# A change to a kernel

A Trainium2 kernel in raw Bass. Each change is traced through the code before it is run; then its result is given, and at the end why.

## The reference

~~~python
import numpy as np
import jax
import jax.numpy as jnp
def _softmax(x, axis=-1):
    return jax.nn.softmax(x, axis=axis)
def _gelu(x):
    return jax.nn.gelu(x, approximate=True)
def _silu(x):
    return jax.nn.silu(x)
def _sigmoid(x):
    return jax.nn.sigmoid(x)
def _layernorm(x, axis=-1, eps=1e-05):
    m = jnp.mean(x, axis=axis, keepdims=True)
    v = jnp.var(x, axis=axis, keepdims=True)
    return (x - m) / jnp.sqrt(v + eps)
def _scatter_add(tgt, idx, src, axis=0):
    return tgt.at[idx].add(src)
def _segment_sum(src, seg, n):
    return jax.ops.segment_sum(src, seg, n)
kernel_name = 'mk_adj_resnorm_d2_adj_r2_5a2d00'
def setup_inputs(seed: int=0):
    np.random.seed(seed)
    _w = jnp.asarray
    def _rec_inputs():
        import jax
        import jax.numpy as jnp
        _gk = jax.random.key(seed)
        x = -0.0003929 + 0.9999 * jax.random.normal(jax.random.fold_in(_gk, 1), (32, 256, 512), jnp.float32)
        _a = jax.random.bernoulli(jax.random.fold_in(_gk, 2), 0.0625, (256, 256))
        _a = jnp.logical_or(_a, jnp.swapaxes(_a, -1, -2))
        _a = jnp.logical_or(_a, jnp.eye(256, dtype=bool))
        _af = _a.astype(jnp.float32)
        _af = _af * jax.random.uniform(jax.random.fold_in(_gk, 3), (256, 256), jnp.float32, 0.05, 0.198159)
        adj = _af
        return (x, adj)
    x, adj = _rec_inputs()
    def _L0_gnn_setup():
        import jax, jax.numpy as jnp
        import numpy as np
        NEG_SLOPE = 0.01
        key = jax.random.key(seed)
        k1, k2, k3, k4, k5 = jax.random.split(key, 5)
        B, C, N, O = (32, 256, 512, 256)
        x = jax.random.normal(k1, (B, C, N), dtype=jnp.float32)
        wq = jax.random.normal(k2, (C,), dtype=jnp.float32) * (1.0 / np.sqrt(C))
        wk = jax.random.normal(k3, (C,), dtype=jnp.float32) * (1.0 / np.sqrt(C))
        wm = jax.random.normal(k4, (O, C), dtype=jnp.float32) * (1.0 / np.sqrt(C))
        bm = jax.random.normal(k5, (O,), dtype=jnp.float32) * 0.01
        return {'x': x, 'wq': wq, 'wk': wk, 'wm': wm, 'bm': bm}
    _L0_gnn_all = _L0_gnn_setup()
    _L0_gnn_in = {k: v for k, v in _L0_gnn_all.items() if k in ('wq', 'wk', 'bm')}
    del _L0_gnn_all
    def _L1_gnn_setup():
        import jax, jax.numpy as jnp
        import numpy as np
        EPS = 1e-08
        def _row_stochastic_causal(A, causal_mask):
            A = A * causal_mask
            deg = jnp.maximum(A.sum(axis=-1, keepdims=True), EPS)
            return A / deg
        key = jax.random.key(seed)
        k = jax.random.split(key, 5)
        B, N, D = (4, 1024, 512)
        s = 1.0 / np.sqrt(D)
        h = jax.random.normal(k[0], (B, N, D), dtype=jnp.float32)
        W_lang = jax.random.normal(k[1], (D, D), dtype=jnp.float32) * s
        W_grav = jax.random.normal(k[2], (D, D), dtype=jnp.float32) * s
        W_V = jax.random.normal(k[3], (D, D), dtype=jnp.float32) * s
        W_O = jax.random.normal(k[4], (D, D), dtype=jnp.float32) * s
        causal_mask = jnp.tril(jnp.ones((N, N), dtype=jnp.float32))
        gate_logit = jnp.zeros((), jnp.float32)
        log_sigma = jnp.zeros((), jnp.float32)
        return {'h': h, 'causal_mask': causal_mask, 'W_lang': W_lang, 'W_grav': W_grav, 'W_V': W_V, 'W_O': W_O, 'gate_logit': gate_logit, 'log_sigma': log_sigma}
    _L1_gnn_all = _L1_gnn_setup()
    _L1_gnn_in = {k: v for k, v in _L1_gnn_all.items() if k in ('W_lang', 'W_grav', 'W_V', 'W_O', 'gate_logit', 'log_sigma')}
    del _L1_gnn_all
    return {'x': x, 'adj': adj, 'L0_gnn_wq': _L0_gnn_in['wq'], 'L0_gnn_wk': _L0_gnn_in['wk'], 'L0_gnn_bm': _L0_gnn_in['bm'], 'L1_gnn_W_lang': _L1_gnn_in['W_lang'], 'L1_gnn_W_grav': _L1_gnn_in['W_grav'], 'L1_gnn_W_V': _L1_gnn_in['W_V'], 'L1_gnn_W_O': _L1_gnn_in['W_O'], 'L1_gnn_gate_logit': _L1_gnn_in['gate_logit'], 'L1_gnn_log_sigma': _L1_gnn_in['log_sigma']}
def reference(x, adj, L0_gnn_wq, L0_gnn_wk, L0_gnn_bm, L1_gnn_W_lang, L1_gnn_W_grav, L1_gnn_W_V, L1_gnn_W_O, L1_gnn_gate_logit, L1_gnn_log_sigma):
    import jax
    import jax.numpy as jnp
    def _L0_gnn_ref(x, wq, wk, wm, bm):
        import jax, jax.numpy as jnp
        import numpy as np
        NEG_SLOPE = 0.01
        q = jnp.einsum('c,bcn->bn', wq, x)
        k = jnp.einsum('c,bcn->bn', wk, x)
        scores = q[:, None, :] + k[:, :, None]
        scores = jnp.where(scores > 0, scores, NEG_SLOPE * scores)
        att = jax.nn.softmax(scores, axis=-1)
        agg = jnp.einsum('bcn,bmn->bcm', x, att)
        out = jnp.einsum('oc,bcm->bom', wm, agg) + bm[None, :, None]
        return jax.nn.relu(out)
    def _L1_gnn_ref(h, causal_mask, W_lang, W_grav, W_V, W_O, gate_logit, log_sigma):
        import jax, jax.numpy as jnp
        import numpy as np
        EPS = 1e-08
        def _row_stochastic_causal(A, causal_mask):
            A = A * causal_mask
            deg = jnp.maximum(A.sum(axis=-1, keepdims=True), EPS)
            return A / deg
        z_l = jnp.einsum('bnd,ed->bne', h, W_lang)
        z_g = jnp.einsum('bnd,ed->bne', h, W_grav)
        v = jnp.einsum('bnd,ed->bne', h, W_V)
        N = h.shape[-2]
        not_eye = 1.0 - jnp.eye(N, dtype=h.dtype)
        zn = z_l / jnp.maximum(jnp.linalg.norm(z_l, axis=-1, keepdims=True), EPS)
        A_l = jnp.maximum(jnp.einsum('bnd,bmd->bnm', zn, zn), 0.0) * not_eye
        sq = jnp.sum(z_g * z_g, axis=-1, keepdims=True)
        d2 = jnp.maximum(sq + jnp.swapaxes(sq, -1, -2) - 2.0 * jnp.einsum('bnd,bmd->bnm', z_g, z_g), 0.0)
        sigma = jnp.exp(log_sigma)
        A_g = jnp.exp(-d2 / (2.0 * sigma * sigma)) * not_eye
        K_l = _row_stochastic_causal(A_l, causal_mask)
        K_g = _row_stochastic_causal(A_g, causal_mask)
        w_l = jax.nn.sigmoid(gate_logit)
        K = w_l * K_l + (1.0 - w_l) * K_g
        out = jnp.einsum('bnm,bmd->bnd', K, v)
        return jnp.einsum('bnd,ed->bne', out, W_O)
    x = _layernorm(x + _L0_gnn_ref(x, L0_gnn_wq, L0_gnn_wk, adj, L0_gnn_bm), axis=-1)
    x = _layernorm(x + _L1_gnn_ref(x, adj, L1_gnn_W_lang, L1_gnn_W_grav, L1_gnn_W_V, L1_gnn_W_O, L1_gnn_gate_logit, L1_gnn_log_sigma), axis=-1)
    return x
_drawn_inputs = setup_inputs
def setup_inputs(seed=0):
    import zlib
    import numpy as np
    out = dict(_drawn_inputs(seed))
    spreads = {}
    factors = {'L0_gnn_wq': 6.186, 'L0_gnn_wk': 5.607, 'L0_gnn_bm': 200.0}
    for name, (base, spread) in spreads.items():
        noise = np.random.default_rng([zlib.crc32(name.encode()), seed]).standard_normal(out[name].shape)
        drawn = base * np.exp(spread * noise) if base else spread * noise
        out[name] = jnp.asarray(drawn.astype(out[name].dtype))
    for name, factor in factors.items():
        out[name] = (out[name] * factor).astype(out[name].dtype)
    return out
~~~

## The kernel

This version passes the check below. Parts that the changes do not touch are left out, as marked.

~~~python
from contextlib import ExitStack
import concourse.bass as bass
from concourse import mybir
F32 = mybir.dt.float32
F16 = mybir.dt.float16
ALU = mybir.AluOpType
ACT = mybir.ActivationFunctionType
AX = mybir.AxisListType
RMAX = bass.bass_isa.ReduceOp.max
P = 128
LN_EPS = 1e-5
DEG_EPS = 1e-8
NORM_EPS2 = 1e-16
SLOPE = 0.01
TOP = 4.0
LN256 = 5.545177444479562
# ... lines 17 to 26 stand in the diff
    x_v = x.rearrange("(t j) (c p) n -> t p j c n", j=2, p=P)
    out_v = out.rearrange("(t j) (c p) n -> t j p c n", j=2, p=P)
    with ExitStack() as ctx:
        def sb(name, shape, dt=F32):
            return ctx.enter_context(nc.sbuf_tensor(name, [P, *shape], dt))
        def sem(name):
            return ctx.enter_context(nc.semaphore(name))
        ident = sb("ident", [P])
        ones = sb("ones", [P])
        ident16, ones16 = sb("ident16", [P], F16), sb("ones16", [P], F16)
        neg16 = sb("neg16", [P], F16)
        mask = sb("mask", [OC, O])
# ... lines 39 to 46 stand in the diff
        qk_raw = sb("qk_raw", [CC, 2])
        knobs = sb("knobs", [2])
# ... lines 49 to 54 stand in the diff
        tiny = sb("tiny", [8])
        eps = sb("eps", [4])
        turn_q, turn_y, turn_o = sb("turn_q", [2]), sb("turn_y", [1]), sb("turn_o", [1])
        x_in = sb("x_in", [2, CC, N])
        x_res = sb("x_res", [2, CC, N])
        x_hi, x_lo = sb("x_hi", [2, CC, N], F16), sb("x_lo", [2, CC, N], F16)
        xw_hi, xw_lo = sb("xw_hi", [2, NC, OW], F16), sb("xw_lo", [2, NC, OW], F16)
# ... lines 62 to 77 left out
        ht_hi, ht_lo = sb("ht_hi", [DC, 2 * O], F16), sb("ht_lo", [DC, 2 * O], F16)
        z_hi, z_lo = sb("z_hi", [2 * DC, 2 * O], F16), sb("z_lo", [2 * DC, 2 * O], F16)
# ... lines 80 to 82 left out
        sq_g, sq_ghi, sq_glo = sb("sq_g", [4]), sb("sq_ghi", [4], F16), sb("sq_glo", [4], F16)
        diag_ghi, diag_glo = sb("diag_ghi", [2, O], F16), sb("diag_glo", [2, O], F16)
        diag_r = sb("diag_r", [4, P])
        a_l, a_g = sb("a_l", [2, OC, O]), sb("a_g", [2, OC, O])
# ... lines 87 to 91 left out
        o_var, o_rstd = sb("o_var", [2 * OC]), sb("o_rstd", [2 * OC])
        wl_raw = agg_t[:].rearrange("p j c n -> p (j c n)").rearrange("p (c n) -> p c n", c=DC)
        wg_raw, wv_raw, wo_raw = y[:], o[:], h[:]
# ... lines 95 to 109 stand in the diff
        s = {n: sem(n) for n in names}
        block = ctx.enter_context(nc.Block())
# ... lines 112 to 120 left out
        def _(sp):
            sp.dma_start(adjT_raw, adjT.rearrange("(c p) o -> p c o", p=P)).then_inc(s["small_loaded"], 16)
            sp.dma_start(qk_raw[:], wqk).then_inc(s["small_loaded"], 16)
            sp.dma_start(bias_m[:], bm).then_inc(s["small_loaded"], 16)
            sp.dma_start(knobs[:, 0:1], gate).then_inc(s["small_loaded"], 16)
            sp.dma_start(knobs[:, 1:2], sigma).then_inc(s["small_loaded"], 16)
# ... lines 127 to 133 stand in the diff
                    wait(sp, s["x_lo_done"], 2 * r)
# ... lines 135 to 142 stand in the diff
                if l1:
                    for j in range(2):
                        sp.wait_ge(s["normed"], 2 * p + j + 1)
                        sp.dma_start(out_v[p, j], o[:, 2 * j:2 * j + 2, :]).then_inc(s["stored"], 16)
# ... lines 147 to 149 left out
        def _(pe):
            def product(dst, parts, skip=False, first=True):
                n = len(parts)
                for i, (ah, al, bh, bl) in enumerate(parts):
                    pe.matmul(dst, ah, bh, start=(i == 0 and first), stop=False, skip_group_check=skip)
# ... lines 155 to 167 stand in the diff
                q, r = p + 1, p + 2
                def k_rows():
                    pe.wait_ge(s["dk_done"], q + 1)
                    for j, b in ((0, 7), (1, 4)):
                        pe.wait_ge(s["xw_lo_done"], 8 * q + 8)
                        n = slice(j * NC, (j + 1) * NC)
                        pe.matmul(bank[b][:], ones16[:], dk_hi[:, n, :].rearrange("p a n -> p (a n)"),
                                  start=True, stop=False)
                        pe.matmul(bank[b][:], ones16[:], dk_lo[:, n, :].rearrange("p a n -> p (a n)"),
# ... lines 177 to 198 stand in the diff
                            if l0:
                                pe.wait_ge(s["t_done"], 2 * q + 2)
# ... lines 201 to 214 stand in the diff
                        rows = slice(k * P, (k + 1) * P)
                        pe_last = product(bank[k][:], [(ht_hi[:, d, rows], ht_lo[:, d, rows],
# ... lines 217 to 223 stand in the diff
                            pe.matmul(halves[6 + j][:, c, :], neg16[:], diag_ghi[:, j, :],
                                      start=False, stop=False, skip_group_check=True)
# ... lines 226 to 232 stand in the diff
                    pe.matmul(bank[0][:], ones[:], diag_r[:].rearrange("p a n -> p (a n)"),
                              start=True, stop=True).then_inc(s["r_mm"], 1)
# ... lines 235 to 265 left out
                if l1:
                    for k in range(4):
# ... lines 268 to 270 left out
                            pe.wait_ge(s["v_lo_done"], 4 * p + 4)
# ... lines 272 to 300 stand in the diff
        @block.scalar
        def _(act):
            def split_setup0():
                act.wait_ge(s["scales0"], 1)
                act.activation(wm_hi[:, :, 0:O], adjT_raw, ACT.Copy, scale=scale[:, 0:1]).then_inc(s["wm_hi_done"], 1)
# ... lines 306 to 318 stand in the diff
                def vb_tile(g):
                    j, n = g // NC, g % NC
# ... lines 321 to 336 left out
                for g in range(8 + 3):
# ... lines 338 to 342 left out
                    if l0 and 2 <= g < 10:
# ... lines 344 to 350 stand in the diff
                    for j in range(2):
                        act.wait_ge(s["clamp_done"], 2 * p + j + 1)
                        act.activation(a_g[:, j], a_g[:, j], ACT.Exp, scale=c_grav[:, 0:1]).then_inc(s["exp_done"], 1)
                if l0:
                    for k in range(8):
                        act.wait_ge(s["den_done"], 8 * q + k + 1)
                        act.activation(agg_t[:, k // NC, k % NC, :], bank[(1, 2, 3, 0)[k % 4]][:, 0:O], ACT.Copy,
                                       scale=den_inv[:, k:k + 1]).then_inc(s["agg_done"], 1)
# ... lines 359 to 364 left out
                if l0:
                    wait(act, s["h_done"], 4 * q)
                    for k in range(4):
# ... lines 368 to 390 stand in the diff
            pipeline(act, step)
        @block.vector
        def _(dve):
            def scales(cols, ready, done, count):
                lo, hi = cols
                dve.wait_ge(ready, 1)
                dve.tensor_scalar(unscale[:, lo:hi], top_all[:, lo:hi], 1e-30, 1.0 / TOP, ALU.max, ALU.mult)\
                   .then_inc(s["setup_a"], 1)
                dve.wait_ge(s["setup_a"], count)
                dve.reciprocal(scale[:, lo:hi], unscale[:, lo:hi]).then_inc(done, 1)
# ... lines 401 to 407 stand in the diff
                dve.memset(xw_lo[:, :, :, O:OW], 0.0).then_inc(s["consts_set"], 1)
                dve.memset(shift[:], LN256).then_inc(s["consts_set"], 1)
# ... lines 410 to 420 left out
                dve.scalar_tensor_tensor(out=wm_lo[:, :, O:OW], in0=qk_raw[:], scalar=scale[:, 1:2], in1=wm_hi[:, :, O:OW],
                                         op0=ALU.mult, op1=ALU.subtract).then_inc(s["wqk_lo_done"], 1)
                dve.tensor_scalar(c_u[:], unscale[:, 1:2], 1.0, None, ALU.mult)
# ... lines 424 to 453 stand in the diff
                dve.wait_ge(s["sig_a"], 1)
                dve.tensor_scalar(tiny[:, 6:7], tiny[:, 0:1], 1.0, None, ALU.add).then_inc(s["sig_d"], 1)
                dve.wait_ge(s["sig_d"], 5)
                dve.reciprocal(tiny[:, 7:8], tiny[:, 6:7]).then_inc(s["sig_d"], 1)
                dve.wait_ge(s["sig_d"], 6)
# ... lines 459 to 468 stand in the diff
                dve.wait_ge(s["mask_cut"], 1)
            def step(p, l1, l0, new):
# ... lines 471 to 480 left out
                def xw_lo_tile(k):
                    dve.wait_ge(s["xw_hi_done"], 8 * r + k + 1)
                    dve.tensor_copy(qk[:, k, :], bank[late[k % 4]][:, O:OW])
                    dve.tensor_tensor(xw_lo[:, k // NC, k % NC, 0:O], bank[late[k % 4]][:, 0:O],
                                      xw_hi[:, k // NC, k % NC, 0:O], ALU.subtract).then_inc(s["xw_lo_done"], 1)
# ... lines 486 to 498 left out
                for g in range(8 + 2):
                    if l1 and g < 8:
                        dve.wait_ge(s["z_hi_done"], 8 * p + g + 1)
                        dve.tensor_tensor(z_lo[:, g, :], bank[g % 4][:], z_hi[:, g, :], ALU.subtract)\
                           .then_inc(s["z_lo_done"], 1)
                    if l0 and g == 1:
# ... lines 505 to 510 stand in the diff
                    for j in range(2):
                        dve.tensor_copy(x_hi[:, j], x_in[:, j]).then_inc(s["x_hi_done"], 1)
                if l1:
# ... lines 514 to 521 left out
                    dve.tensor_scalar(sq_lc[:], sq_l[:], c_norm[:, 0:1], None, ALU.max).then_inc(s["sq_lc_done"], 1)
                    for k in range(4):
                        j, c = k // 2, k % 2
                        dve.wait_ge(s["s_mm"], 4 * p + 3 + j)
                        block_ = halves[6 + j][:, c, c * P:(c + 1) * P]
                        last = dve.scalar_tensor_tensor(out=diag_junk[:, 4 + k, :], in0=block_, scalar=0.5,
                                                        in1=ident[:], op0=ALU.mult, op1=ALU.mult,
# ... lines 529 to 537 stand in the diff
                        dve.tensor_scalar(diag_ghi[:, k // 2, rows], ident16[:], sq_ghi[:, k:k + 1], None, ALU.mult)
                    dve.wait_ge(s["sq_glo_done"], p + 1)
                    for k in range(4):
                        rows = slice((k % 2) * P, (k % 2 + 1) * P)
# ... lines 542 to 626 left out
                elif l0:
                    for k in range(8):
                        den(k)
                        split_wvo(k)
# ... lines 631 to 645 stand in the diff
                    dve.tensor_scalar(turn_y[:], y_stat[:, 3, 0:1], 1.0, None, ALU.mult)
# ... lines 647 to 655 left out
                if l0:
                    dve.wait_ge(s["y_rstd_done"], q + 1)
                    dve.wait_ge(s["y_mv_done"], q + 1)
                    wait(dve, s["o_done"], 4 * q)
# ... lines 660 to 676 stand in the diff
                    dve.tensor_copy(k_hi[:], qk[:, :, 1]).then_inc(s["k_hi_done"], 1)
                    dve.wait_ge(s["k_hi_done"], r + 1)
                    dve.tensor_tensor(k_lo[:], qk[:, :, 1], k_hi[:], ALU.subtract).then_inc(s["k_lo_done"], 1)
# ... lines 680 to 686 left out
                    wait(dve, s["uv_done"], r)
                    for j in range(2):
# ... lines 689 to 695 stand in the diff
                        dve.wait_ge(s["o_done"], 4 * p + k + 1)
# ... lines 697 to 712 left out
        def _(pool):
# ... lines 714 to 720 left out
            def largest(cols, ready, done):
                pool.wait_ge(ready, 1)
                pool.partition_all_reduce(top_all[:, cols[0]:cols[1]], top_part[:, cols[0]:cols[1]], P, RMAX)\
                    .then_inc(done, 1)
# ... lines 725 to 728 left out
            def step(p, l1, l0, new):
                q, r = p + 1, p + 2
                if l0:
                    wait(pool, s["ot_mm"], 8 * q)
                    for g in range(8):
                        pool.wait_ge(s["att_hi_done"], 8 * q + g + 1)
# ... lines 735 to 740 stand in the diff
                    pool.tensor_tensor(r_l[:], sq_lc[:], exponent[:], ALU.pow).then_inc(s["r_l_done"], 1)
                if new:
                    if isinstance(p, int) and p == -1:
                        largest((4, 5), s["topv"], s["topv_all"])
                    wait(pool, s["wx_mm"], 8 * r)
                    for j in range(2):
                        pool.wait_ge(s["x_hi_done"], 2 * r + j + 1)
# ... lines 748 to 765 stand in the diff
                    pool.tensor_tensor(o_var[:], o_mv[:, :, 1], eps[:], ALU.add).then_inc(s["o_var_done"], 1)
                    pool.wait_ge(s["o_var_done"], p + 1)
                    wait(pool, s["normed"], 2 * p)
# ... lines 769 to 772 left out
def kernel(**inputs):
# ... lines 774 to 777 left out
    laid = {
        "x": a["x"],
        "adj": a["adj"],
# ... lines 781 to 788 stand in the diff
        "sigma": np.broadcast_to(a["L1_gnn_log_sigma"].reshape(1, 1), (P, 1)),
# ... lines 790 to 800 left out
~~~

## The check

Each version is built for the chip and then run in the instruction-level simulator with its race detector on. The run must end, and the outputs must be finite and agree with the reference within bounds. A version can fail by a data race, a semaphore race, a deadlock, NaN or inf, wrong values, a read of memory that it has not written, or a refusal by the build. The simulator fills memory that was never written with NaN and refuses most reads of bytes that still belong to an earlier tile.

## Change 1, to the kernel above

~~~diff
--- before.py
+++ after.py
@@ -17,10 +17,10 @@
 def wait(engine, semaphore, count):
     if not (isinstance(count, int) and count <= 0):
         engine.wait_ge(semaphore, count)
-def build(nc, x, adj, adjT, wqk, bm, wlT, wgT, wv, woT, gate, sigma, out):
+def build(nc, x, adj, adjT, wqk, bm, wl, wg, wv, woT, gate, sigma, out):
     B, C, N = x.shape
     O = adj.shape[0]
-    D = wlT.shape[0]
+    D = wl.shape[0]
     PAIRS = B // 2
     CC, OC, NC, DC = C // P, O // P, N // P, D // P
     assert C == O == 2 * P and N == D == 4 * P
@@ -39,8 +39,8 @@
         exponent = sb("exponent", [4])
         shift = sb("shift", [1])
         bias_m = sb("bias_m", [OC])
-        wl_hi, wl_lo = sb("wl_hi", [DC, D], F16), sb("wl_lo", [DC, D], F16)
-        wg_hi, wg_lo = sb("wg_hi", [DC, D], F16), sb("wg_lo", [DC, D], F16)
+        ul_hi, ul_lo = sb("ul_hi", [DC, D], F16), sb("ul_lo", [DC, D], F16)
+        ug_hi, ug_lo = sb("ug_hi", [DC, D], F16), sb("ug_lo", [DC, D], F16)
         wvo_hi, wvo_lo = sb("wvo_hi", [DC, D], F16), sb("wvo_lo", [DC, D], F16)
         OW = O + 2
         wm_hi, wm_lo = sb("wm_hi", [CC, OW], F16), sb("wm_lo", [CC, OW], F16)
@@ -49,6 +49,8 @@
         top_part, top_all = sb("top_part", [8]), sb("top_all", [8])
         scale = sb("scale", [8])
         unscale = sb("unscale", [8])
+        half_scale = sb("half_scale", [2])
+        top_gram = sb("top_gram", [2, 3])
         c_u, c_v, c_a, c_b = (sb(n, [1]) for n in ("c_u", "c_v", "c_a", "c_b"))
         c_grav, c_wl, c_wg, c_out = (sb(n, [1]) for n in ("c_grav", "c_wl", "c_wg", "c_out"))
         c_norm = sb("c_norm", [4])
@@ -95,15 +97,18 @@
         adjT_raw = att[:].rearrange("p a n -> p (a n)")[:, 0:CC * O].rearrange("p (c n) -> p c n", c=CC)
         bank = [ctx.enter_context(nc.psum_tensor(f"bank{i}", [P, 512], F32)) for i in range(8)]
         halves = [b[:].rearrange("p (c n) -> p c n", c=2) for b in bank]
+        wvo_bank = (7, 4, 5, 6)
+        gram_rows = (((0, 0, 0), (1, 1, 0), (3, 1, 3 * P), (2, 2, 0)),
+                     ((0, 3, 0), (1, 6, 0), (3, 6, 3 * P), (2, 2, 2 * P)))
         late = (6, 7, 4, 5)
         names = """x_loaded xr_loaded small_loaded wl_loaded wg_loaded wv_loaded wo_loaded mask_loaded stored
-            consts_set mask_cut top0 top0_all top1 top1_all topv topv_all scales0 scales1 scalev setup_a
-            setup_d setup_p wm_hi_done wqk_hi_done wl_hi_done wvo_hi_done wm_lo_done wqk_lo_done wl_lo_done
+            consts_set mask_cut top0 top0_all top_l top_l_all top_g top_g_all topv topv_all scales0 scales_l scales_g scalev half_l half_g gram_mm gram_part u_hi_done u_lo_done setup_a
+            setup_d setup_p wm_hi_done wqk_hi_done wvo_hi_done wm_lo_done wqk_lo_done
             wvo_lo_done wvo_mm sig_a sig_d
             x_hi_done x_lo_done wx_mm xw_hi_done xw_lo_done k_mm k_hi_done k_lo_done dk_done q_part_done q_max_done q_rel_done uv_done
             t_done ab_done vb_done att_done att_hi_done att_lo_done ot_mm den_done agg_done to_mm relu_done
-            y_done y_stat_done y_mv_done y_var_done y_rstd_done h_done ht_mm ht_hi_done ht_lo_done
-            z_mm z_hi_done z_lo_done s_mm sq_l_done sq_lc_done r_l_done sq_g_done sq_ghi_done sq_glo_done diag_g_done diag_r_done g_mm clamp_done
+            y_done y_odd_done y_stat_done y_mv_done y_var_done y_rstd_done h_done ht_mm ht_hi_done ht_lo_done
+            z_mm z_hi_done z_lo_done t_mm tcopy_done s_mm sq_l_done sq_lc_done r_l_done sq_g_done sq_ghi_done sq_glo_done diag_g_done diag_r_done g_mm clamp_done
             exp_done v_mm v_hi_done v_lo_done r_mm mr_done al_done dl_done sl_done ag_done dgr_done sg_done
             kl_done k_done kt_mm kt_hi_done kt_lo_done o_mm o_done o_stat_done o_mv_done o_var_done o_rstd_done
             normed""".split()
@@ -127,7 +132,8 @@
             def step(p, l1, l0, new):
                 q, r = p + 1, p + 2
                 if l0:
-                    wait(sp, s["y_done"], 4 * q)
+                    wait(sp, s["y_done"], 2 * q)
+                    wait(sp, s["y_odd_done"], 2 * q)
                     wait(sp, s["x_loaded"], 16 * (q + 1))
                     sp.dma_start(x_res[:], x_in[:]).then_inc(s["xr_loaded"], 16)
                 if new:
@@ -135,8 +141,8 @@
                     wait(sp, s["xr_loaded"], 16 * r)
                     sp.dma_start(x_in[:], x_v[r]).then_inc(s["x_loaded"], 16)
                 if isinstance(p, int) and p == -2:
-                    sp.dma_start(wl_raw, wlT.rearrange("(c p) e -> p c e", p=P)).then_inc(s["wl_loaded"], 16)
-                    sp.dma_start(wg_raw, wgT.rearrange("(c p) e -> p c e", p=P)).then_inc(s["wg_loaded"], 16)
+                    sp.dma_start(wl_raw, wl.rearrange("(c p) d -> p c d", p=P)).then_inc(s["wl_loaded"], 16)
+                    sp.dma_start(wg_raw, wg.rearrange("(c p) d -> p c d", p=P)).then_inc(s["wg_loaded"], 16)
                     sp.dma_start(wv_raw, wv.rearrange("(c p) d -> p c d", p=P)).then_inc(s["wv_loaded"], 16)
                     sp.dma_start(wo_raw, woT.rearrange("(c p) e -> p c e", p=P)).then_inc(s["wo_loaded"], 16)
                     sp.dma_start(mask[:], adj.rearrange("(c p) m -> p c m", p=P)).then_inc(s["mask_loaded"], 16)
@@ -155,13 +161,29 @@
                     pe.matmul(dst, ah, bl, start=False, stop=False, skip_group_check=skip)
                     last = pe.matmul(dst, al, bh, start=False, stop=(i == n - 1), skip_group_check=skip)
                 return last
+            def gram(kind):
+                raw = (wl_raw, wg_raw)[kind]
+                pe.wait_ge(s[("wl_loaded", "wg_loaded")[kind]], 16)
+                for i, (d, b, col) in enumerate(gram_rows[kind]):
+                    width = D - d * P
+                    if kind == 1 and i == 1:
+                        pe.wait_ge(s["xw_lo_done"], 8)
+                    if kind == 1 and i == 3:
+                        pe.wait_ge(s["u_lo_done"], 1)
+                    for f in range(DC):
+                        last = pe.matmul(bank[b][:, col:col + width], raw[:, f, d * P:(d + 1) * P],
+                                         raw[:, f, d * P:D], start=(f == 0 and i != 2),
+                                         stop=(f == DC - 1), skip_group_check=True)
+                last.then_inc(s["gram_mm"], 1)
             def fuse_weights():
                 pe.wait_ge(s["wv_loaded"], 16)
                 pe.wait_ge(s["wo_loaded"], 16)
                 pe.wait_ge(s["t_done"], 2)
                 for d in range(DC):
+                    if d == DC - 1:
+                        pe.wait_ge(s["u_lo_done"], 2)
                     for f in range(DC):
-                        last = pe.matmul(bank[late[d]][:], wv_raw[:, f, d * P:(d + 1) * P], wo_raw[:, f, :],
+                        last = pe.matmul(bank[wvo_bank[d]][:], wv_raw[:, f, d * P:(d + 1) * P], wo_raw[:, f, :],
                                          start=(f == 0), stop=(f == DC - 1))
                     last.then_inc(s["wvo_mm"], 1)
             def step(p, l1, l0, new):
@@ -177,22 +199,22 @@
                                   start=False, stop=True).then_inc(s["k_mm"], 1)
                 if l0 and not l1:
                     k_rows()
+                    gram(1)
                     fuse_weights()
                 if l1:
                     for g in range(8):
-                        hi, lo = (wl_hi, wl_lo) if g < 4 else (wg_hi, wg_lo)
-                        e = slice((g % 4) * P, (g % 4 + 1) * P)
+                        hi, lo = (ul_hi, ul_lo) if g < 4 else (ug_hi, ug_lo)
+                        block_e = DC - 1 - g % 4
+                        e = slice(block_e * P, (block_e + 1) * P)
                         if g == 0:
-                            if isinstance(p, int) and p == 0:
-                                pe.wait_ge(s["wl_lo_done"], 2)
                             pe.wait_ge(s["ht_lo_done"], 4 * p + 4)
                         if g >= 4:
                             pe.wait_ge(s["z_lo_done"], 8 * p + g - 3)
                         product(bank[g % 4][:], [(hi[:, d, e], lo[:, d, e], ht_hi[:, d, :], ht_lo[:, d, :])
-                                                 for d in range(DC)]).then_inc(s["z_mm"], 1)
+                                                 for d in range(block_e + 1)]).then_inc(s["z_mm"], 1)
                         if g == 1 and l0:
                             k_rows()
-                    for k in range(4):
+                    def t_product(k):
                         kind, j = k // 2, k % 2
                         pe.wait_ge(s["z_lo_done"], 8 * p + 4 * kind + 4)
                         if k == 0:
@@ -201,14 +223,30 @@
                                 pe.wait_ge(s["xw_lo_done"], 8 * q + 8)
                             else:
                                 pe.wait_ge(s["o_done"], 4 * p)
+                        cols = slice(j * O, (j + 1) * O)
                         for c in range(OC):
                             rows = slice(j * O + c * P, j * O + (c + 1) * P)
-                            cols = slice(j * O, (j + 1) * O)
                             last = product(halves[4 + k][:, c, :],
                                            [(z_hi[:, 4 * kind + e, rows], z_lo[:, 4 * kind + e, rows],
-                                             z_hi[:, 4 * kind + e, cols], z_lo[:, 4 * kind + e, cols])
+                                             ht_hi[:, e, cols], ht_lo[:, e, cols])
                                             for e in range(DC)], skip=True, first=(c == 0))
+                        last.then_inc(s["t_mm"], 1)
+                    def add_transposed(k):
+                        kind, j = k // 2, k % 2
+                        t_copy = (a_l, a_g)[kind]
+                        pe.wait_ge(s["tcopy_done"], 4 * p + k + 1)
+                        for c in range(OC):
+                            for m in range(OC):
+                                last = pe.matmul(halves[4 + k][:, c, m * P:(m + 1) * P],
+                                                 t_copy[:, j, m, c * P:(c + 1) * P], ident[:],
+                                                 start=False, stop=True, skip_group_check=True)
                         last.then_inc(s["s_mm"], 1)
+                    t_product(0)
+                    t_product(1)
+                    t_product(2)
+                    add_transposed(0)
+                    add_transposed(1)
+                    t_product(3)
                     if isinstance(p, int) and p == 0:
                         pe.wait_ge(s["wvo_lo_done"], 4)
                     def v_product(k):
@@ -217,7 +255,10 @@
                                                         wvo_hi[:, d, :], wvo_lo[:, d, :]) for d in range(DC)])
                         pe_last.then_inc(s["v_mm"], 1)
                     v_product(0)
+                    add_transposed(2)
+                    add_transposed(3)
                     v_product(1)
+                    v_product(2)
                     for j in range(2):
                         pe.wait_ge(s["diag_g_done"], 2 * p + j + 1)
                         for c in range(OC):
@@ -226,7 +267,6 @@
                             last = pe.matmul(halves[6 + j][:, c, :], neg16[:], diag_glo[:, j, :],
                                              start=False, stop=True, skip_group_check=True)
                         last.then_inc(s["g_mm"], 1)
-                    v_product(2)
                     v_product(3)
                     pe.wait_ge(s["diag_r_done"], p + 1)
                     pe.wait_ge(s["v_lo_done"], 4 * p + 1)
@@ -272,29 +312,36 @@
                         product(bank[late[k]][:], [(kt_hi[:, j, m, c], kt_lo[:, j, m, c],
                                                       v_hi[:, 2 * j + m, :], v_lo[:, 2 * j + m, :])
                                                      for m in range(OC)]).then_inc(s["o_mm"], 1)
+                def wx_product(k):
+                    j, n = k // NC, slice((k % NC) * P, (k % NC + 1) * P)
+                    if isinstance(p, int) and p == -1 and k < 4:
+                        pe.wait_ge(s["wvo_lo_done"], 4)
+                    if k % 4 == 0:
+                        pe.wait_ge(s["x_lo_done"], 2 * r + j + 1)
+                    if k < 4:
+                        wait(pe, s["o_done"], 4 * p + k + 1)
+                    else:
+                        pe.wait_ge(s["xw_lo_done"], 8 * r + k - 3)
+                    product(bank[late[k % 4]][:, 0:OW],
+                            [(x_hi[:, j, c, n], x_lo[:, j, c, n], wm_hi[:, c, :], wm_lo[:, c, :])
+                             for c in range(CC)]).then_inc(s["wx_mm"], 1)
                 if new:
                     if isinstance(p, int) and p == -2:
                         pe.wait_ge(s["wm_lo_done"], 1)
                         pe.wait_ge(s["wqk_lo_done"], 1)
-                    for k in range(8):
-                        j, n = k // NC, slice((k % NC) * P, (k % NC + 1) * P)
-                        if isinstance(p, int) and p == -1 and k < 4:
-                            pe.wait_ge(s["wvo_lo_done"], k + 1)
-                        if k % 4 == 0:
-                            pe.wait_ge(s["x_lo_done"], 2 * r + j + 1)
-                        if k < 4:
-                            wait(pe, s["o_done"], 4 * p + k + 1)
-                        else:
-                            pe.wait_ge(s["xw_lo_done"], 8 * r + k - 3)
-                        product(bank[late[k % 4]][:, 0:OW],
-                                [(x_hi[:, j, c, n], x_lo[:, j, c, n], wm_hi[:, c, :], wm_lo[:, c, :])
-                                 for c in range(CC)]).then_inc(s["wx_mm"], 1)
+                    for k in range(4):
+                        wx_product(k)
                 if l0:
                     pe.wait_ge(s["h_done"], 4 * q + 4)
                     for d in range(DC):
                         for k in range(4):
                             last = pe.transpose(bank[d][:, k * P:(k + 1) * P], h[:, k, d * P:(d + 1) * P], ident[:])
                         last.then_inc(s["ht_mm"], 1)
+                if new:
+                    for k in range(4, 8):
+                        wx_product(k)
+                if isinstance(p, int) and p == -2:
+                    gram(0)
             pe.wait_ge(s["consts_set"], 7)
             pe.wait_ge(s["setup_p"], 5)
             pipeline(pe, step)
@@ -306,13 +353,19 @@
                 act.activation(wm_hi[:, :, O:OW], qk_raw[:], ACT.Copy, scale=scale[:, 1:2]).then_inc(s["wqk_hi_done"], 1)
                 act.activation(tiny[:, 0:1], knobs[:, 0:1], ACT.Exp, scale=-1.0)
                 act.activation(tiny[:, 1:2], knobs[:, 1:2], ACT.Exp, scale=-2.0).then_inc(s["sig_a"], 1)
-            def split_setup1():
-                act.wait_ge(s["scales1"], 1)
-                act.activation(wl_hi[:], wl_raw, ACT.Copy, scale=scale[:, 2:3]).then_inc(s["wl_hi_done"], 1)
-                act.activation(wg_hi[:], wg_raw, ACT.Copy, scale=scale[:, 3:4]).then_inc(s["wl_hi_done"], 1)
+            def u_hi(kind):
+                act.wait_ge(s[("half_l", "half_g")[kind]], 1)
+                hi = (ul_hi, ug_hi)[kind]
+                for d, b, col in gram_rows[kind]:
+                    last = act.activation(hi[:, d, d * P:(d + 1) * P], bank[b][:, col:col + P], ACT.Copy,
+                                          scale=half_scale[:, kind:kind + 1])
+                    if d < DC - 1:
+                        last = act.activation(hi[:, d, (d + 1) * P:D], bank[b][:, col + P:col + D - d * P], ACT.Copy,
+                                              scale=scale[:, 2 + kind:3 + kind])
+                last.then_inc(s["u_hi_done"], 1)
             def wvo_hi_tile(d):
                 act.wait_ge(s["scalev"], 1)
-                act.activation(wvo_hi[:, d, :], bank[late[d]][:], ACT.Copy, scale=scale[:, 4:5])\
+                act.activation(wvo_hi[:, d, :], bank[wvo_bank[d]][:], ACT.Copy, scale=scale[:, 4:5])\
                    .then_inc(s["wvo_hi_done"], 1)
             def step(p, l1, l0, new):
                 q, r = p + 1, p + 2
@@ -344,7 +397,13 @@
                         vb_tile(g - 2)
                     if l0 and g >= 3:
                         att_hi_tile(g - 3)
-                if l1:
+                    if isinstance(p, int) and p == -1 and g == 5:
+                        u_hi(1)
+                if l1:
+                    for k in range(4):
+                        act.wait_ge(s["t_mm"], 4 * p + k + 1)
+                        act.activation((a_l, a_g)[k // 2][:, k % 2], halves[4 + k], ACT.Copy)\
+                           .then_inc(s["tcopy_done"], 1)
                     for k in range(4):
                         act.wait_ge(s["v_mm"], 4 * p + k + 1)
                         act.activation(v_hi[:, k, :], bank[k][:], ACT.Copy).then_inc(s["v_hi_done"], 1)
@@ -368,23 +427,28 @@
                         act.wait_ge(s["to_mm"], 4 * q + k + 1)
                         act.activation(y[:, k, :], bank[(k + 1) % 4][:], ACT.Relu, bias=bias_m[:, k % 2:k % 2 + 1],
                                        scale=unscale[:, 0:1]).then_inc(s["relu_done"], 1)
-                if new:
-                    for k in range(8):
-                        act.wait_ge(s["wx_mm"], 8 * r + k + 1)
-                        act.activation(xw_hi[:, k // NC, k % NC, 0:O], bank[late[k % 4]][:, 0:O], ACT.Copy)\
-                           .then_inc(s["xw_hi_done"], 1)
-                if isinstance(p, int) and p == -2:
-                    split_setup1()
+                def xw_hi_tile(k):
+                    act.wait_ge(s["wx_mm"], 8 * r + k + 1)
+                    act.activation(xw_hi[:, k // NC, k % NC, 0:O], bank[late[k % 4]][:, 0:O], ACT.Copy)\
+                       .then_inc(s["xw_hi_done"], 1)
+                if new:
+                    for k in range(4):
+                        xw_hi_tile(k)
                 if l0:
                     for d in range(DC):
                         act.wait_ge(s["ht_mm"], 4 * q + d + 1)
                         act.activation(ht_hi[:, d, :], bank[d][:], ACT.Copy).then_inc(s["ht_hi_done"], 1)
+                if new:
+                    for k in range(4, 8):
+                        xw_hi_tile(k)
                 if new:
                     act.wait_ge(s["q_rel_done"], r + 1)
                     wait(act, s["att_done"], 8 * r)
                     wait(act, s["vb_done"], 8 * r)
                     act.activation(u_col[:], q_rel[:], ACT.Exp, scale=c_u[:, 0:1])
                     act.activation(v_col[:], q_rel[:], ACT.Exp, scale=c_v[:, 0:1]).then_inc(s["uv_done"], 1)
+                if isinstance(p, int) and p == -2:
+                    u_hi(0)
             split_setup0()
             act.wait_ge(s["setup_d"], 1)
             act.wait_ge(s["consts_set"], 7)
@@ -401,7 +465,7 @@
             def setup0():
                 dve.memset(ones[:], 1.0).then_inc(s["consts_set"], 1)
                 dve.memset(ones16[:], 1.0).then_inc(s["consts_set"], 1)
-                dve.memset(neg16[:], -32768.0).then_inc(s["consts_set"], 1)
+                dve.memset(neg16[:], -16.0).then_inc(s["consts_set"], 1)
                 dve.wait_ge(s["setup_p"], 5)
                 dve.tensor_copy(ident16[:], ident[:]).then_inc(s["consts_set"], 1)
                 dve.memset(xw_hi[:, :, :, O:OW], 1.0).then_inc(s["consts_set"], 1)
@@ -424,30 +488,48 @@
                 dve.tensor_scalar(c_v[:], unscale[:, 1:2], SLOPE, None, ALU.mult)
                 dve.tensor_scalar(c_a[:], unscale[:, 1:2], 1.0 - SLOPE, None, ALU.mult)
                 dve.tensor_scalar(c_b[:], unscale[:, 1:2], SLOPE - 1.0, None, ALU.mult).then_inc(s["setup_d"], 1)
-            def scales_w():
-                dve.wait_ge(s["wl_loaded"], 16)
-                dve.tensor_reduce(top_part[:, 2:3], wl_raw, AX.XY, ALU.max, apply_absolute_value=True)
-                dve.wait_ge(s["wg_loaded"], 16)
-                dve.tensor_reduce(top_part[:, 3:4], wg_raw, AX.XY, ALU.max, apply_absolute_value=True)\
-                   .then_inc(s["top1"], 1)
-                scales((2, 4), s["top1_all"], s["scales1"], 2)
-            def split_w():
-                for i, (lo, hi, raw) in enumerate(((wl_lo, wl_hi, wl_raw), (wg_lo, wg_hi, wg_raw))):
-                    dve.wait_ge(s["wl_hi_done"], i + 1)
-                    dve.scalar_tensor_tensor(out=lo[:], in0=raw, scalar=scale[:, 2 + i:3 + i], in1=hi[:],
-                                             op0=ALU.mult, op1=ALU.subtract).then_inc(s["wl_lo_done"], 1)
+            def gram_top(kind):
+                dve.wait_ge(s["gram_mm"], kind + 1)
+                for i, (b, lo, hi) in enumerate((((0, 0, D), (1, 0, D), (2, 0, 2 * P)),
+                                                 ((3, 0, D), (6, 0, D), (2, 2 * P, D)))[kind]):
+                    last = dve.tensor_reduce(top_gram[:, kind, i:i + 1], bank[b][:, lo:hi], AX.X, ALU.max,
+                                             apply_absolute_value=True)
+                last.then_inc(s["gram_part"], 1)
+                dve.wait_ge(s["gram_part"], kind + 1)
+                dve.tensor_reduce(top_part[:, 2 + kind:3 + kind], top_gram[:, kind, :], AX.X, ALU.max)\
+                   .then_inc(s[("top_l", "top_g")[kind]], 1)
+            def gram_scales(kind):
+                ready, done, half = (("top_l_all", "scales_l", "half_l"), ("top_g_all", "scales_g", "half_g"))[kind]
+                scales((2 + kind, 3 + kind), s[ready], s[done], 2 + kind)
+                dve.wait_ge(s[done], 1)
+                dve.tensor_scalar(half_scale[:, kind:kind + 1], scale[:, 2 + kind:3 + kind], 0.5, None, ALU.mult)\
+                   .then_inc(s[half], 1)
+            def u_lo(kind):
+                dve.wait_ge(s["u_hi_done"], kind + 1)
+                dve.wait_ge(s[("half_l", "half_g")[kind]], 1)
+                hi, lo = ((ul_hi, ul_lo), (ug_hi, ug_lo))[kind]
+                for d, b, col in gram_rows[kind]:
+                    own, rest = slice(d * P, (d + 1) * P), slice((d + 1) * P, D)
+                    last = dve.scalar_tensor_tensor(out=lo[:, d, own], in0=bank[b][:, col:col + P],
+                                                    scalar=half_scale[:, kind:kind + 1], in1=hi[:, d, own],
+                                                    op0=ALU.mult, op1=ALU.subtract)
+                    if d < DC - 1:
+                        last = dve.scalar_tensor_tensor(out=lo[:, d, rest], in0=bank[b][:, col + P:col + D - d * P],
+                                                        scalar=scale[:, 2 + kind:3 + kind], in1=hi[:, d, rest],
+                                                        op0=ALU.mult, op1=ALU.subtract)
+                last.then_inc(s["u_lo_done"], 1)
             def split_wvo(k):
                 if k < 4:
                     dve.wait_ge(s["wvo_mm"], k + 1)
-                    dve.tensor_reduce(tiny[:, 2 + k:3 + k], bank[late[k]][:], AX.X, ALU.max,
+                    dve.tensor_reduce(tiny[:, 2 + k:3 + k], bank[wvo_bank[k]][:], AX.X, ALU.max,
                                       apply_absolute_value=True).then_inc(s["sig_d"], 1)
                 elif k == 4:
                     dve.wait_ge(s["sig_d"], 4)
                     dve.tensor_reduce(top_part[:, 4:5], tiny[:, 2:2 + DC], AX.X, ALU.max).then_inc(s["topv"], 1)
-                    scales((4, 5), s["topv_all"], s["scalev"], 3)
+                    scales((4, 5), s["topv_all"], s["scalev"], 4)
                 for d in {5: (0,), 6: (1,), 7: (2, 3)}.get(k, ()):
                     dve.wait_ge(s["wvo_hi_done"], d + 1)
-                    dve.scalar_tensor_tensor(out=wvo_lo[:, d, :], in0=bank[late[d]][:], scalar=scale[:, 4:5],
+                    dve.scalar_tensor_tensor(out=wvo_lo[:, d, :], in0=bank[wvo_bank[d]][:], scalar=scale[:, 4:5],
                                              in1=wvo_hi[:, d, :], op0=ALU.mult, op1=ALU.subtract)\
                        .then_inc(s["wvo_lo_done"], 1)
             def constants():
@@ -459,10 +541,8 @@
                 dve.tensor_scalar(c_wl[:], tiny[:, 7:8], 256.0, None, ALU.mult)
                 dve.tensor_scalar(c_wg[:], tiny[:, 7:8], -256.0, 256.0, ALU.mult, ALU.add)
                 dve.tensor_scalar(c_out[:], unscale[:, 4:5], 1.0 / 256.0, None, ALU.mult)
-                dve.scalar_tensor_tensor(out=c_grav[:], in0=unscale[:, 3:4], scalar=unscale[:, 3:4],
-                                         in1=tiny[:, 1:2], op0=ALU.mult, op1=ALU.mult)
-                dve.scalar_tensor_tensor(out=tiny[:, 6:7], in0=scale[:, 2:3], scalar=NORM_EPS2,
-                                         in1=scale[:, 2:3], op0=ALU.mult, op1=ALU.mult).then_inc(s["setup_d"], 1)
+                dve.tensor_scalar(c_grav[:], tiny[:, 1:2], unscale[:, 3:4], None, ALU.mult)
+                dve.tensor_scalar(tiny[:, 6:7], scale[:, 2:3], NORM_EPS2, None, ALU.mult).then_inc(s["setup_d"], 1)
                 dve.wait_ge(s["setup_d"], 2)
                 dve.tensor_scalar(c_norm[:], ones[:, 0:4], tiny[:, 6:7], None, ALU.mult).then_inc(s["setup_d"], 1)
                 dve.wait_ge(s["setup_d"], 3)
@@ -505,6 +585,13 @@
                         t_rows()
                     if l0 and g >= 2:
                         att_tile(g - 2)
+                    if isinstance(p, int) and p == -1:
+                        if g == 4:
+                            gram_top(1)
+                        if g == 5:
+                            gram_scales(1)
+                        if g == 7:
+                            u_lo(1)
                 if new:
                     dve.wait_ge(s["x_loaded"], 16 * (r + 1))
                     wait(dve, s["wx_mm"], 8 * r)
@@ -529,9 +616,9 @@
                                                         accum_out=sq_g[:, k:k + 1])
                     last.then_inc(s["sq_g_done"], 1)
                     dve.wait_ge(s["sq_g_done"], p + 1)
-                    dve.tensor_scalar(sq_ghi[:], sq_g[:], 2.0 ** -15, None, ALU.mult).then_inc(s["sq_ghi_done"], 1)
+                    dve.tensor_scalar(sq_ghi[:], sq_g[:], 2.0 ** -4, None, ALU.mult).then_inc(s["sq_ghi_done"], 1)
                     dve.wait_ge(s["sq_ghi_done"], p + 1)
-                    dve.scalar_tensor_tensor(out=sq_glo[:], in0=sq_g[:], scalar=2.0 ** -15, in1=sq_ghi[:],
+                    dve.scalar_tensor_tensor(out=sq_glo[:], in0=sq_g[:], scalar=2.0 ** -4, in1=sq_ghi[:],
                                              op0=ALU.mult, op1=ALU.subtract).then_inc(s["sq_glo_done"], 1)
                     for k in range(4):
                         rows = slice((k % 2) * P, (k % 2 + 1) * P)
@@ -631,15 +718,20 @@
                     constants()
                 if l0:
                     def y_stat_tile(k):
-                        dve.wait_ge(s["y_done"], 4 * q + k + 1)
+                        if k % 2:
+                            dve.wait_ge(s["y_odd_done"], 2 * q + k // 2 + 1)
+                        else:
+                            dve.wait_ge(s["y_done"], 2 * q + k // 2 + 1)
                         dve.bn_stats(y_stat[:, k, :], y[:, k, :]).then_inc(s["y_stat_done"], 1)
                     dve.wait_ge(s["xr_loaded"], 16 * (q + 1))
-                    for k in range(4):
+                    for k in (0, 2):
                         dve.wait_ge(s["relu_done"], 4 * q + k + 1)
                         dve.tensor_tensor(y[:, k, :], y[:, k, :], x_res[:, k // 2, k % 2, :], ALU.add)\
                            .then_inc(s["y_done"], 1)
-                        if k >= 1:
-                            y_stat_tile(k - 1)
+                        if k == 0:
+                            y_stat_tile(0)
+                    y_stat_tile(1)
+                    y_stat_tile(2)
                     y_stat_tile(3)
                     wait(dve, s["y_rstd_done"], q)
                     dve.wait_ge(s["y_stat_done"], 4 * q + 4)
@@ -660,17 +752,18 @@
                     for k in range(4):
                         dve.tensor_scalar(h[:, k, :], y[:, k, :], y_mv[:, k, 0:1], y_rstd[:, k:k + 1],
                                           ALU.subtract, ALU.mult).then_inc(s["h_done"], 1)
-                if isinstance(p, int) and p == -2:
-                    scales_w()
                 if new:
                     wait(dve, s["uv_done"], r)
-                    for k in range(8):
+                    for k in range(4):
                         xw_lo_tile(k)
                 if l0:
                     for d in range(DC):
                         dve.wait_ge(s["ht_hi_done"], 4 * q + d + 1)
                         dve.tensor_tensor(ht_lo[:, d, :], bank[d][:], ht_hi[:, d, :], ALU.subtract)\
                            .then_inc(s["ht_lo_done"], 1)
+                if new:
+                    for k in range(4, 8):
+                        xw_lo_tile(k)
                 if new:
                     dve.wait_ge(s["xw_lo_done"], 8 * r + 8)
                     dve.tensor_reduce(q_part[:], q_cols, AX.X, ALU.max).then_inc(s["q_part_done"], 1)
@@ -689,7 +782,9 @@
                         last = dve.tensor_scalar(q_rel[:, j, :], q_cols[:, j, :], q_max[:, j:j + 1], None, ALU.subtract)
                     last.then_inc(s["q_rel_done"], 1)
                     if isinstance(p, int) and p == -2:
-                        split_w()
+                        gram_top(0)
+                        gram_scales(0)
+                        u_lo(0)
                 if l1:
                     wait(dve, s["o_rstd_done"], p)
                     for k in range(4):
@@ -735,6 +830,8 @@
                         n = (g // NC, g % NC)
                         pool.tensor_tensor(att_lo[:, n[0], n[1], :], att[:, g % 2, :], att_hi[:, n[0], n[1], :],
                                            ALU.subtract).then_inc(s["att_lo_done"], 1)
+                        if isinstance(p, int) and p == -1 and g == 1:
+                            largest((3, 4), s["top_g"], s["top_g_all"])
                 if l1:
                     pool.wait_ge(s["sq_lc_done"], p + 1)
                     wait(pool, s["sl_done"], p)
@@ -748,18 +845,22 @@
                         pool.tensor_tensor(x_lo[:, j], x_in[:, j], x_hi[:, j], ALU.subtract)\
                             .then_inc(s["x_lo_done"], 1)
                 if l0:
+                    pool.wait_ge(s["xr_loaded"], 16 * (q + 1))
+                    for k in (1, 3):
+                        pool.wait_ge(s["relu_done"], 4 * q + k + 1)
+                        pool.tensor_tensor(y[:, k, :], y[:, k, :], x_res[:, k // 2, k % 2, :], ALU.add)\
+                            .then_inc(s["y_odd_done"], 1)
                     pool.wait_ge(s["y_mv_done"], q + 1)
                     pool.tensor_tensor(y_var[:], y_mv[:, :, 1], eps[:], ALU.add).then_inc(s["y_var_done"], 1)
                     pool.wait_ge(s["y_var_done"], q + 1)
                     wait(pool, s["h_done"], 4 * q)
                     pool.tensor_tensor(y_rstd[:], y_var[:], exponent[:], ALU.pow).then_inc(s["y_rstd_done"], 1)
-                if isinstance(p, int) and p == -2:
-                    largest((2, 4), s["top1"], s["top1_all"])
                 if new:
                     pool.wait_ge(s["q_part_done"], r + 1)
                     pool.tensor_tensor(turn_q[:], q_part[:], q_part[:], ALU.add)
                     pool.partition_all_reduce(q_max[:], q_part[:], P, RMAX).then_inc(s["q_max_done"], 1)
                 if isinstance(p, int) and p == -2:
+                    largest((2, 3), s["top_l"], s["top_l_all"])
                     cut_mask()
                 if l1:
                     pool.wait_ge(s["o_mv_done"], p + 1)
@@ -781,8 +882,8 @@
         "adjT": a["adj"].T,
         "wqk": np.stack([a["L0_gnn_wq"], a["L0_gnn_wk"]], -1).reshape(2, P, 2).transpose(1, 0, 2),
         "bm": a["L0_gnn_bm"].reshape(2, P).T,
-        "wlT": a["L1_gnn_W_lang"].T,
-        "wgT": a["L1_gnn_W_grav"].T,
+        "wl": a["L1_gnn_W_lang"],
+        "wg": a["L1_gnn_W_grav"],
         "wv": a["L1_gnn_W_V"],
         "woT": a["L1_gnn_W_O"].T,
         "gate": np.broadcast_to(a["L1_gnn_gate_logit"].reshape(1, 1), (P, 1)),
~~~

### Trace

1. Hunks in order.
- Signature: `wlT, wgT` become `wl, wg`, and `D = wl.shape[0]`.
- Buffers: `wl_hi..wg_lo` become `ul_hi..ug_lo` at the same size. New `half_scale` [2] and `top_gram` [2,3].
- Tables: `wvo_bank=(7,4,5,6)` and `gram_rows`. Semaphores are added, and `y_odd_done` splits `y_done`.
- SP: waits on 2q of each y semaphore; row-major weight loads.
- PE: `gram`, `fuse_weights` on new banks, triangular z, `t_product`/`add_transposed`, moved `v_product(2)`, `wx_product` split 4+4.
- ACT: `u_hi`, t copies into `a_l`/`a_g`, `xw_hi_tile` split.
- DVE: `neg16` -16, `gram_top`, `gram_scales`, `u_lo`, new constants, 2^-4, y even rows only, xw_lo split.
- Pool: `largest((3,4))`, y odd rows, `largest((2,3))`.
- Host: `wl`, `wg` untransposed.

2. Algebra. z_l = h Wᵀ, and z zᵀ = h G hᵀ with G = WᵀW. Take U upper triangular with half the diagonal, so G = U + Uᵀ. `raw[:, f, d*P:(d+1)*P]` against `raw[:, f, d*P:D]` sums over e, giving G[d block, d..]. Each diagonal block is stored whole and scaled by 0.5: a full symmetric block halved plus its transpose restores it. z[e] = sum over d ≤ e of U[d,e]ᵀ h[d], and `range(block_e + 1)` covers exactly that. T = z·h, and T + Tᵀ = h G hᵀ. The algebra holds.

3. Order of z. `block_e = DC-1-g%4` puts block 3 in slot `4*kind+0`. `z_hi[:, g, :]` is indexed by g, while `t_product` pairs `z_hi[:, 4*kind + e]` with `ht_hi[:, e, cols]`. Question: does slot e hold block e? Only if the copies store it reversed. The ACT z_hi line is not printed, but the DVE line is unchanged: `dve.tensor_tensor(z_lo[:, g, :], bank[g % 4][:], z_hi[:, g, :], ...)`. At g=0, bank 0 holds block 3, and z_lo slot 0 subtracts z_hi slot 0, so slot 0 is block 3. At e=0, `t_product` multiplies slot 0, block 3, by `ht[:, 0]`, block 0. For a product of z with itself the permutation did not matter; here it does. The sum becomes sum over e of z[3-e]·h[e].

4. That step depends on whether `ht_hi[:, e]` is block e. `pe.transpose(bank[d]..., h[:, k, d*P:(d+1)*P])` and `ht_hi[:, d, :]` from `bank[d]` give block d in natural order. The z product uses `hi[:, d, e]` with `ht_hi[:, d, :]`, consistent with natural order. `ul_hi[:, d, d*P:...]` is natural in both axes, and `e = slice(block_e*P, ...)` is an output block. The mispairing stands for both kinds: T = Σ z[3-e]ᵀ h[e], which is not h U h.

5. Size of the effect. A true T diagonal is half the squared norm: G's trace is near D=512, so |z|² is around 512. The mispaired sum has a diagonal around zero mean and possibly negative. `sq_lc` clamps at `c_norm` (tiny), and the pow gives a huge 1/norm where the diagonal is negative. Then A_l has garbage rows; whether anything becomes infinite must be examined.

6. Finite or not. `tiny6 = scale*1e-16`, `r_l = pow(sq_lc, exponent)`; with exponent -0.5 presumably, that is at most about 1e8. A_l then is bounded by about 512·scale·1e16, finite in fp32. `_row_stochastic` normalises. The fp16 splits are of kernel values after normalisation, times 256; a row normalised to one stays below 256. Gravity: d2 is clamped, and the exponential of a nonpositive value is finite. If the diagonal of the distance is inconsistent, clamping gives exp(0)=1 at most. The diagonal rows in `diag_r` go through fp32 `ones`. The lines are partly left out, so infinity is possible but not shown. `sq_ghi` = sq·2^-4: with scale, TOP=4 bounds G entries; the diagonal sum of order 512·4 over 16 fits fp16.

7. Gram banks at p=-2. Rows: d0→bank 0 cols 0:512; d1→bank 1 width 384; d3→bank 1 col 384, width 128, `start=False` as i==2; d2→bank 2 width 256. Bank 1's first group cleared the bits, so columns 384:512 overwrite then accumulate. For kind 1, d2→bank 2 col 256 with start, after `u_lo_done >= 1`, so kind 0's half is already consumed. d1 goes to bank 6 after `xw_lo_done >= 8`. Bank 3 has earlier users only in phases that q=-1 skips. `gram_top` covers 0:D of banks 0, 1 and 0:256 of bank 2, all written.

8. Bank 3 under kind 1 at p=-1: `u_lo(1)` runs at g=7, while `t`, `ot` and den use banks in `(1,2,3,0)`. `ot_mm` for den follows attention; DVE's den(k) sits after the g loop, and PE's ot product, left out, is guarded there by unseen waits. `fuse_weights` precedes it on PE, and its last tile waits `u_lo_done >= 2`, so PE passes only after bank 3 is read. That closes it.

9. Deadlock at p=-1. DVE gram_top(1) at g=4 needs gram_mm 2; PE's gram(1) follows k_rows and needs u_lo 1, done in step -2. Pool's `largest((3,4))` at g==1 follows att_lo of g=1, needing att_hi 2, which needs att_tile(1) at DVE g=3. gram_scales at g=5 then proceeds. ACT u_hi(1) at g=5 has done att_hi up to 2. DVE u_lo at g=7 needs it; ACT's g=5 needs att tiles up to DVE g about 5. It closes. Setup counts: `setup_a` 1 is scales0, then 2, 3, 4 match kinds 0, 1 and v.

10. Step -2 order: DVE gram_top(0) after q_rel; Pool `largest((2,3))` after q_max; ACT u_hi(0) after uv. PE gram(0) needs only `wl_loaded` and the DVE reads of banks 4-7 are elsewhere. No cycle.

11. y split: Pool's y rows 1, 3 read `x_res` after `xr_loaded`; stats wait on `y_odd_done` 2q+1, 2q+2; SP waits both. Later readers of y wait behind stats. Pool operands are SBUF. `a_l` copies at tcopy reuse: prior readers in the previous step are guarded by `t_mm`, through PE waits on k_rows/o_done, which follow the old kl chain. The transpose-add uses fp32 `ident` and adds onto T with bits set. It closes.

12. Weighing: nothing earlier on the schedule is shown to stop the run. The reversed block pairing between z slots and `ht` is certain unless the unprinted z_hi line reverses slots, and the printed z_lo line contradicts a one-sided reversal: z_lo reads `z_hi[:, g]` against the same bank. The forecast is wrong values, with finite results the likelier end.

Verdict before the run: it gives wrong values (chance of passing: 6 in 100).

### Result

The version gave wrong values.

~~~text
output 0 (32, 256, 512): relative error 3.161e-01 (under 2e-2 is asked for); farthest at (19, 232, 315): 1.3476073741912842 for -1.4032021760940552
~~~

## Trying a fix

Step 3 found this fault: slot e of `z_hi` holds block 3-e and meets block e of `ht_hi`. The relative error 3.161e-01 in output 0 is that mispairing, finite as step 12 weighed. The repair is to index `ht_hi` and `ht_lo` with `DC - 1 - e`.

~~~diff
--- before.py
+++ after.py
@@ -229,5 +229,5 @@
                             last = product(halves[4 + k][:, c, :],
                                            [(z_hi[:, 4 * kind + e, rows], z_lo[:, 4 * kind + e, rows],
-                                             ht_hi[:, e, cols], ht_lo[:, e, cols])
+                                             ht_hi[:, DC - 1 - e, cols], ht_lo[:, DC - 1 - e, cols])
                                             for e in range(DC)], skip=True, first=(c == 0))
                         last.then_inc(s["t_mm"], 1)
~~~

With the index reversed, each z slot meets its own block of h, so T = h U h and T plus its transpose gives h G h for both kinds. The same four `ht` blocks are read, all complete before z starts, so no wait or count changes. What remains is a second numerical fault in the left-out similarity lines; the printed scale powers and the 2^-4 and -16 pair agree, which makes that unlikely. Chance of passing: 92 in 100.

The patched version passed the check.

The pass confirms that the block pairing was the only fault this check catches on its inputs. The patched version was not run on a chip. The patch cures the fault for both kinds and gives up nothing: the triangular z products, their order and every wait stay. The cause speaks of `z_hi`, whose writing line is left out; the printed `z_lo` line bears it out. No other printed place needs mending, and no hunk was tested alone.

## Why change 1 failed

A sum over blocks of two tensors is right only if both sides name the same block for each term, so slots filled in descending order and read in ascending order need a descending index on the other side where its blocks are in natural order. The rule comes from the code's arithmetic, and a chip would compute the same wrong sum. Before the change z was multiplied by z from one slot index, in which slot order cancels, and its blocks were made in natural order.

The trace in hindsight. The forecast was right, and by the real cause. Step 3 decided it, and step 4 closed it. Step 8 has one slip, on which its conclusion does not rest: it puts `t` on the banks `(1,2,3,0)`, while `k_rows` writes banks 7 and 4 and `fuse_weights` waits on `t_done` before it reuses them. Step 6 rested on left-out lines for the exponent and the row sums; the check reported wrong values and not NaN or inf, which settles that doubt for these inputs. Steps 8 and 11 leaned on unseen lines for the attention product and the earlier readers of `a_l` and `a_g`, and step 9 on unseen lines for the attention tiles. The patched version passed with those lines unchanged, so the simulator raised no race or deadlock there; that settles nothing about the chip.

To carry over. When a change alters the order in which blocks are stored, or replaces a product of a tensor with itself by a product of two tensors, check by number which block each storage slot holds on both sides.
